# A change to a kernel

A Trainium2 kernel in raw Bass. Each change is traced through the code before it is run; then its result is given, and at the end why.

## The inputs

From the reference program:

~~~python
kernel_name = 'mk_prb_d1_jaxref_r8_654f49'
~~~

The reference program's inputs, by name, type and shape:

~~~text
L0_attn_x: float32 [2, 1024, 128]
L0_attn_Wq: float32 [128, 128]
L0_attn_Wk: float32 [128, 128]
L0_attn_Wv: float32 [128, 128]
L0_attn_Wo: float32 [128, 128]
L0_attn_lambda_q1: float32 [8]
L0_attn_lambda_k1: float32 [8]
L0_attn_lambda_q2: float32 [8]
L0_attn_lambda_k2: float32 [8]
L0_ffn_W1: float32 [128, 32]
L0_ffn_b1: float32 [32]
L0_ffn_W2: float32 [32, 8]
L0_ffn_b2: float32 [8]
L0_ffn_Wa: float32 [8, 128, 512]
L0_ffn_Wb: float32 [8, 512, 128]
~~~

## The kernel

This version passes the check below. Parts that the changes do not touch are left out, as marked.

~~~python
from contextlib import ExitStack
import math
import numpy as np
import concourse.bass as bass
from concourse import mybir
ALU = mybir.AluOpType
ACT = mybir.ActivationFunctionType
F32 = mybir.dt.float32
F32R = mybir.dt.float32r
I32 = mybir.dt.int32
AX = mybir.AxisListType
P = 128
BATCH, SEQ = 2, 1024
TOKENS = BATCH * SEQ
TILES = TOKENS // P
TB = SEQ // P
BANK = 512
CHUNKS = TOKENS // BANK
CB = SEQ // BANK
HEADS, SUBHEADS, DQ, DV = 8, 16, 8, 16
# ... lines 21 to 25 left out
QUAD = 32
GJ = P // QUAD
GB = SUBHEADS // GJ
GROUPS = BATCH * GB
PROD_ROWS = 3 * DQ
MAX_ROW = PROD_ROWS
ZONES, TOP_K, FF, ROUTER = 8, 3, 512, 32
FC = FF // P
PICKS = TOP_K * BATCH
UZ = CB * FC
UNITS = PICKS * UZ
H_LEAD = 3
H_BUFS = 4
ROT_BUFS = 6
WARM_UP = 30
STEPS = SEQ // BANK * TB
# ... lines 42 to 50 stand in the diff
NB = BANK // QUAD
HALF_U = NB * DV
# ... lines 53 to 83 stand in the diff
HEADS_BANK = RING + (0,)
# ... lines 85 to 92 stand in the diff
    return slice(QUAD * j, QUAD * (j + 1))
def build(nc, x, wqkv, wo, lam, w1, b1, w2, b2, wa, wb, consts, tables, out):
    with ExitStack() as ctx:
        def sem(name):
            return ctx.enter_context(nc.semaphore(name))
        ps = ctx.enter_context(nc.psum_tensor("ps", [P, 8, BANK], F32))
        base = (nc.sbuf_base + 31) // 32 * 32
        ctx.enter_context(nc.sbuf_tensor("arena", [P, ARENA // 4], F32))
        def region(start, *parts):
            at, made = start, []
            for name, shape, dt in parts:
                made.append(nc.alloc_sbuf_tensor_at(name, shape, dt, offset=base + at))
# ... lines 105 to 117 stand in the diff
            ("ss", [P, CHUNKS, QUAD], F32), ("sd", [P, CHUNKS, QUAD], F32), ("sums", [P, CHUNKS], F32), ("pooled", [P, BATCH], F32), ("hid", [ROUTER, BATCH], F32), ("rt", [BATCH, 256], F32),
# ... lines 119 to 126 stand in the diff
            ("rope", [P, 2, BANK], F32))
        (ropeH, ropeL, w_in, wH, wL), r3 = region(
            r2, ("ropeH", [P, 2, SEQ], F32R), ("ropeL", [P, 2, SEQ], F32R),
            ("w_in", [P, 5, P], F32), ("wH", [P, 5, P], F32R), ("wL", [P, 5, P], F32R))
        (zT, Vg), r3b = region(
            r2, ("zT", [P, TOKENS], F32), ("Vg", [P, 2, TB, 2, QUAD], F32))
        (wa_raw, wb_raw, waH, waL, wb_f, h, rot), r4 = region(
            r3, ("wa_raw", [P, 2, FF], F32), ("wb_raw", [P, 2, FF], F32),
# ... lines 135 to 143 stand in the diff
        ident = cst[:, C_ID:C_ID + P]
# ... lines 145 to 159 stand in the diff
        zeros_done, warm, mv_done, sd_done, shift_done, xn_done, xa_done = sem("zeros_done"), sem("warm"), sem("mv_done"), sem("sd_done"), sem("shift_done"), sem("xn_done"), sem("xa_done")
        xt_done, xh_done, xl_done, id_done = sem("xt_done"), sem("xh_done"), sem("xl_done"), sem("id_done")
        wh_done, w_split = sem("wh_done"), sem("w_split")
        proj_done, rot_done, rope_done, ropeh_done, ropel_done = (
            sem("proj_done"), sem("rot_done"), sem("rope_done"), sem("ropeh_done"), sem("ropel_done"))
        v_done, v_out = sem("v_done"), sem("v_out")
        sums_done, pool_done, hid_ps, hid_sb, logit_ps, negl, expl, wsel, wb_ps, wbc_done = (
            sem("sums_done"), sem("pool_done"), sem("hid_ps"), sem("hid_sb"), sem("logit_ps"),
            sem("negl"), sem("expl"), sem("wsel"), sem("wb_ps"), sem("wbc_done"))
        pick_done = sem("pick_done")
# ... lines 170 to 177 stand in the diff
        st_done = [sem("st_first"), sem("st_second")]
        exp_done, e_free, vg_done, a_out, at_done, rsum_done, u_free = (
            sem("exp_done"), sem("e_free"), sem("vg_done"), sem("a_out"),
            sem("at_done"), sem("rsum_done"), sem("u_free"))
        heads_ps, sq_done, ss_done, std_done, rcp_done, rms_done, an_done, ant_done, o_ps, o_done = (
            sem("heads_ps"), sem("sq_done"), sem("ss_done"), sem("std_done"), sem("rcp_done"), sem("rms_done"),
            sem("an_done"), sem("ant_done"), sem("o_ps"), sem("o_done"))
        block = ctx.enter_context(nc.Block())
        @block.sync
        def _(sp):
            for b in range(BATCH):
                sp.dma_start(X[:, b * TB:(b + 1) * TB, :],
# ... lines 190 to 214 stand in the diff
                return sp.value_load(pick[b:b + 1, place:place + 1], min_val=0, max_val=ZONES - 1)
            def raw_load(e, zone):
                sp.sem_inc(sp_waited, 1)
                sp.dma_start(wa_raw[:, e % 2, :], wa[zone]).then_inc(raw_in[e % 2], 16)
                sp.dma_start(wb_raw[:, e % 2, :], wb[zone]).then_inc(raw_in[e % 2], 16)
            def raw_next(e):
                sp.wait_ge(wa_split, e + 1)
                sp.sem_inc(sp_waited, 1)
                sp.wait_ge(wb_done, e + 1)
# ... lines 224 to 232 stand in the diff
                sp.wait_ge(slot_read, half_slot(hx) + 1)
                for part, row in ((maxH, MAX_ROW), (maxL, MAX_ROW + 1)):
                    dst = Q[row:P:QUAD, i % KQ_BUFS, half * BANK:(half + 1) * BANK].bitcast(F32)
                    sp.dma_start(dst.rearrange("j (t c) -> j t c", c=P), part[:, half, :].bitcast(F32)).then_inc(qmax_in, 16)
                sp.wait_ge(qmax_in, 32 * (hx + 1))
                sp.sem_inc(sp_waited, 1)
            scratch(0)
            sp.wait_ge(scr_out, 48)
            scratch(1)
            sp.wait_ge(pick_done, 2)
# ... lines 243 to 255 stand in the diff
            sp.wait_ge(scr_out, 48 * 3)
            raw_next(1)
            scratch(3)
            sp.wait_ge(scr_out, 48 * 4)
# ... lines 260 to 275 stand in the diff
                sp.dma_start(out[c * BANK:(c + 1) * BANK, :].rearrange("(n p) d -> p n d", p=P),
                             RES[:, c * FC:(c + 1) * FC, :]).then_inc(out_done, 16)
            sp.wait_ge(out_done, 16 * CHUNKS)
        @block.gpsimd
# ... lines 280 to 287 stand in the diff
            def wa_zone(e):
                par = e % 2
                pool.wait_ge(raw_in[par], 32 * (e // 2 + 1))
                if e >= 2:
                    pool.wait_ge(g1_done, UZ * (e - 1))
                    pool.sem_inc(pool_waited, 1)
# ... lines 294 to 297 left out
            for m in range(2 * BATCH * CB):
                n, c = m // CB, m % CB
                pool.wait_ge(rot_done, 2 * (m + 1))
                if m >= 2:
                    pool.wait_ge(ropel_done, m - 1)
                nc.gpsimd.tensor_tensor(rope[:, m % 2, :], rot[:, m % ROT_BUFS, 0, :], rot[:, m % ROT_BUFS, 1, :],
# ... lines 304 to 310 stand in the diff
                                      rope[:, m % 2, :]).then_inc(ropeh_done, 1)
                pool.wait_ge(ropeh_done, m + 1)
                nc.gpsimd.tensor_tensor(ropeL[:, n % 2, c * BANK:(c + 1) * BANK], rope[:, m % 2, :],
                                        ropeH[:, n % 2, c * BANK:(c + 1) * BANK],
                                        ALU.subtract).then_inc(ropel_done, 1)
# ... lines 316 to 318 left out
            for e in range(3, PICKS):
                wa_zone(e)
            pool.wait_ge(scr_out, 48 * 2 * BATCH)
            def v_group(i, par):
                pool.sem_inc(pool_waited, 1)
                nc.gpsimd.tensor_copy(Vg[:, par].rearrange("p a h d -> p (a h d)"),
                                      V1[:, bass.ts(i, TB * 2 * QUAD)]).then_inc(vg_done, 1)
            pool.wait_ge(v_out, CHUNKS)
            v_group(0, 0)
            v_group(1, 1)
            pool.sem_inc(u_free, 2)
            for a in range(2 * GROUPS - 1):
                th = a % 2
                pool.wait_ge(rsum_done, a + 1)
                nc.gpsimd.tensor_tensor(
                    U[:, bass.ts(a, HALF_U)].rearrange("p (k c) -> p k c", c=DV), products(th),
                    rsum[:, th, :].unsqueeze(2).broadcast_to([P, NB, DV]), ALU.mult).then_inc(u_free, 1)
# ... lines 336 to 339 left out
        def _(act):
# ... lines 341 to 343 left out
            act.wait_ge(fills, 1)
            nc.scalar.activation(lt[:, 7:8], eps[:], ACT.Sqrt).then_inc(warm, 1)
            for b in range(BATCH):
                act.wait_ge(mv_done, TB * (b + 1))
                nc.scalar.activation(rstd[:, b * TB:(b + 1) * TB], mv[:, b * TB:(b + 1) * TB, 1], ACT.Sqrt,
# ... lines 349 to 352 left out
            for c in range(CHUNKS):
                if c < BATCH:
                    act.wait_ge(shift_done, c + 1)
                    for n in range(c * TB + FC, (c + 1) * TB):
                        nc.scalar.activation(XN[:, n, :], X[:, n, :], ACT.Identity, scale=rstd[:, n:n + 1],
                                             bias=shift[:, n:n + 1]).then_inc(xa_done, 1)
                act.wait_ge(xt_done, c + 1)
                nc.scalar.activation(xnH[:, c * BANK:(c + 1) * BANK], ps[:, c, :], ACT.Copy).then_inc(xh_done, 1)
            nc.scalar.activation(identR[:], ident, ACT.Copy).then_inc(id_done, 1)
            def values_out(c):
                act.wait_ge(v_done, c + 1)
                for k in range(FC):
                    last = nc.scalar.activation(
# ... lines 366 to 372 stand in the diff
            nc.scalar.activation(hid[:], ps[0:ROUTER, 7, 8:8 + BATCH], ACT.Tanh, bias=b1_in[:, 0:1]).then_inc(hid_sb, 1)
            act.wait_ge(lam_ps, 1)
            nc.scalar.activation(lam_e[:], ps[:, 7, 32:34], ACT.Exp).then_inc(lam_exp, 1)
            values_out(1)
            act.wait_ge(negl, 1)
            nc.scalar.activation(rt[:, 8:16], ps[0:BATCH, 7, 16:16 + ZONES], ACT.Exp, bias=rt[:, 0:1]).then_inc(expl, 1)
            for c in range(2, CHUNKS):
                values_out(c)
            def gelu(n):
                act.wait_ge(g1_done, n + 1)
                act.wait_ge(hs_free, n + 1)
                nc.scalar.activation(h[:, n % H_BUFS, :], ps[:, 6 + n % 2, :], ACT.Gelu_apprx_tanh).then_inc(gelu_done, 1)
            def sums_copy(c):
                act.wait_ge(hs_free, H_BUFS + sum_steps(c))
                nc.scalar.activation(zT[:, c * BANK:(c + 1) * BANK], ps[:, c, :], ACT.Copy).then_inc(z_out, 1)
            for n in range(UNITS):
                gelu(n)
                for c in range(CHUNKS - 1):
                    if n == sum_steps(c) + 2:
                        act.wait_ge(scr_out, 48 * 2 * BATCH)
                        sums_copy(c)
            nc.scalar.activation(lt[:, 6:7], eps[:], ACT.Exp).then_inc(warm, 1)
# ... lines 395 to 407 left out
            def roots(c, end):
                act.wait_ge(ss_done, end)
                nc.scalar.activation(sd[:, c:end, :], ss[:, c:end, :], ACT.Sqrt, scale=1.0 / DV,
                                     bias=epsc[:, 0:1]).then_inc(std_done, 1)
            def evacuate(a, th):
                act.wait_ge(e_free, 2 + TB * (a + 1))
                act.wait_ge(u_free, a + 1)
                nc.scalar.activation(A[:, th, :], ps[:, B_PV, :], ACT.Copy).then_inc(a_out, 1)
# ... lines 416 to 431 left out
        def _(dve):
# ... lines 433 to 437 left out
            nc.vector.memset(Q[:, 1, 0:BANK].bitcast(F32), 0.0).then_inc(zeros_done, 1)
            for b in range(BATCH):
                dve.wait_ge(x_in[b], 16)
                for n in range(b * TB, (b + 1) * TB):
                    last = nc.vector.bn_stats(stats[:, n, :], X[:, n, :])
# ... lines 443 to 458 left out
            for c in range(CHUNKS):
                dve.wait_ge(xh_done, c + 1)
                nc.vector.tensor_tensor(xnL[:, c * BANK:(c + 1) * BANK], ps[:, c, :],
                                        xnH[:, c * BANK:(c + 1) * BANK], ALU.subtract).then_inc(xl_done, 1)
                nc.vector.tensor_reduce(sums[:, c:c + 1], ps[:, c, :], AX.X, ALU.add).then_inc(sums_done, 1)
            dve.wait_ge(s_in, 16 * 6)
            nc.vector.tensor_tensor(lam_p[:], lam_in[:, 0:4:2], lam_in[:, 1:4:2], ALU.mult).then_inc(lam_prod, 1)
            dve.wait_ge(sums_done, CHUNKS)
            link(nc.vector.tensor_tensor(pooled[:], sums[:, 0:CHUNKS:CB], sums[:, 1:CHUNKS:CB], ALU.add))
            nc.vector.tensor_scalar(pooled[:], pooled[:], 1.0 / SEQ, None, ALU.mult).then_inc(pool_done, 1)
            dve.wait_ge(tab_in, 16)
            def rotary(m):
                kind, c = (m // CB) % 2, m % CB
# ... lines 472 to 481 left out
            def wb_zone(e):
                par = e % 2
                dve.wait_ge(raw_in[par], 32 * (e // 2 + 1))
                if e >= 2:
                    dve.wait_ge(hs_free, H_BUFS + UZ * (e - 1))
# ... lines 487 to 489 left out
            nc.vector.tensor_reduce(rt[:, 0:1], ps[0:BATCH, 7, 16:16 + ZONES], AX.X, ALU.max,
                                    negate=True).then_inc(negl, 1)
# ... lines 492 to 510 left out
            place = cst[0:BATCH, C_PLACE:C_PLACE + TOP_K * ZONES].rearrange("b (r e) -> b r e", e=ZONES)
            zone = cst[0:BATCH, C_ZONE:C_ZONE + TOP_K * ZONES].rearrange("b (r e) -> b r e", e=ZONES)
            link(nc.vector.tensor_tensor(at, rt[:, 24:32].unsqueeze(1).broadcast_to([BATCH, TOP_K, ZONES]), place,
# ... lines 514 to 516 left out
            link(nc.vector.tensor_reduce(rt[:, 35:35 + TOP_K], both[:, 1], AX.X, ALU.add))
            nc.vector.tensor_scalar(pick[:], rt[:, 35:35 + TOP_K], ZONES - 1.0, None, ALU.min).then_inc(pick_done, 1)
            link(nc.vector.tensor_tensor(both[:, 0], at, rt[:, 16:24].unsqueeze(1).broadcast_to([BATCH, TOP_K, ZONES]),
                                         ALU.mult))
            link(nc.vector.tensor_reduce(rt[:, 32:32 + TOP_K], both[:, 0], AX.X, ALU.add))
            link(nc.vector.tensor_reduce(rt[:, 3:4], rt[:, 32:32 + TOP_K], AX.X, ALU.add))
            link(nc.vector.reciprocal(rt[:, 4:5], rt[:, 3:4]))
            nc.vector.tensor_scalar(rt[:, 48:48 + TOP_K], rt[:, 32:32 + TOP_K], rt[:, 4:5], None,
                                    ALU.mult).then_inc(wsel, 1)
            rotary(4)
            dve.wait_ge(wb_ps, 1)
            nc.vector.tensor_copy(wbc[:], ps[:, 7, 64:64 + PICKS]).then_inc(wbc_done, 1)
            dve.wait_ge(wbc_done, 1)
            rotary(5)
# ... lines 531 to 543 stand in the diff
                nc.vector.tensor_copy(maxH[:, hx % 2, :], ps[0:16, bank, 0:P]).then_inc(maxh_done, 1)
# ... lines 545 to 568 stand in the diff
                                                ALU.subtract, ALU.subtract))
            link(nc.vector.tensor_scalar(ab, nl, -1.0, None, ALU.mult))
            link(nc.vector.tensor_tensor(ab, ab, nl, ALU.max))
            link(nc.vector.tensor_scalar(ab, ab, 1.0, None, ALU.add))
# ... lines 573 to 575 left out
            link(nc.vector.tensor_scalar(epsc[:], c2, EPS, SQRT_LEAST, ALU.mult, ALU.max))
            link(nc.vector.tensor_scalar(limit[:], c2, FLT_MAX, None, ALU.mult))
            link(nc.vector.tensor_tensor(nlc, nl, cc, ALU.mult))
            link(nc.vector.tensor_scalar(comb[:], cst[:, C_E0:C_E0 + 2 * QUAD], cc, None, ALU.mult))
            nc.vector.scalar_tensor_tensor(comb[:], cst[:, C_E1:C_E1 + 2 * QUAD], nlc, comb[:],
# ... lines 581 to 598 stand in the diff
                else:
                    dve.wait_ge(at_done, 2 * a + 2)
                    nc.vector.reciprocal(rsum[:, th, :],
                                         AT[:, th, :].rearrange("p (k c) -> p k c", c=QUAD)[:, :, DV]).then_inc(rsum_done, 1)
            def normalise_last():
                a = 2 * GROUPS - 1
                dve.wait_ge(rsum_done, a + 1)
                nc.vector.tensor_tensor(U[:, a * HALF_U:].rearrange("p (k c) -> p k c", c=DV), products(1),
                                        rsum[:, 1, :].unsqueeze(2).broadcast_to([P, NB, DV]), ALU.mult).then_inc(u_free, 1)
            def square_sums(c):
                dve.wait_ge(sq_done, c + 1)
                nc.vector.tensor_reduce(ss[:, c, :], sq[c % 2].rearrange("p (n v) -> p n v", v=DV), AX.X,
                                        ALU.add).then_inc(ss_done, 1)
            def shares(c, end):
                last_one = int(end == CHUNKS)
                dve.wait_ge(std_done, last_one + 1)
                nc.vector.reciprocal(sd[:, c:end, :], sd[:, c:end, :]).then_inc(rcp_done, 1)
                dve.wait_ge(rcp_done, last_one + 1)
                nc.vector.scalar_tensor_tensor(sd[:, c:end, :], ss[:, c:end, :], limit[:, 0:1], sd[:, c:end, :],
                                               ALU.is_le, ALU.mult).then_inc(rms_done, 1)
# ... lines 619 to 633 stand in the diff
                    square_sums(0)
                    square_sums(1)
            square_sums(2)
            for part in range(3):
                query_rows(2 * GROUPS - 1, 1, part)
            normalise_last()
            shares(0, CHUNKS - 1)
# ... lines 641 to 643 left out
            shares(CHUNKS - 1, CHUNKS)
# ... lines 645 to 647 left out
        def _(pe):
            mm = nc.tensor.matmul
            def keep_warm(n):
                for _ in range(n):
                    mm(ps[:, 7, :], Q[:, 1, 0:P], Q[:, 1, 0:BANK], start=True, stop=True)
# ... lines 653 to 655 left out
            for c in range(CHUNKS):
                pe.wait_ge(xa_done if c % CB else xn_done, FC * (c // CB + 1))
                for k in range(FC):
                    last = nc.tensor.transpose(ps[:, c, k * P:(k + 1) * P], XN[:, c * FC + k, :], ident)
                last.then_inc(xt_done, 1)
# ... lines 661 to 667 left out
            def project(k):
                m, r = k // 2, k % 2
                kind, c = (m // CB) % 2, (m // (2 * CB)) * CB + m % CB
# ... lines 671 to 676 left out
            def values(c):
                pe.wait_ge(sums_done, c + 1)
                for k in range(FC):
                    t = slice((c * FC + k) * P, (c * FC + k + 1) * P)
                    last = three(ps[:, c, k * P:(k + 1) * P], xnH[:, t], xnL[:, t], wH[:, 4, :], wL[:, 4, :], True, True)
                last.then_inc(v_done, 1)
# ... lines 683 to 689 left out
            mm(ps[0:ROUTER, 7, 8:8 + BATCH], w1_in[:], pooled[:], start=True, stop=True).then_inc(hid_ps, 1)
# ... lines 691 to 693 left out
            mm(ps[:, 7, 32:34], cst[0:DQ, C_ONE:C_ONE + P], lam_p[:], start=True, stop=True).then_inc(lam_ps, 1)
            pe.wait_ge(lam_exp, 1)
            mm(ps[0:BATCH, 7, 16:16 + ZONES], hid[:], w2_in[:], start=True, stop=False)
            mm(ps[0:BATCH, 7, 16:16 + ZONES], cst[0:1, C_ONE:C_ONE + BATCH], b2_in[:], start=False,
# ... lines 698 to 704 left out
            for b in range(BATCH):
                last = mm(ps[:, 7, 64 + b * TOP_K:64 + (b + 1) * TOP_K], cst[0:BATCH, C_SEL + b * P:C_SEL + (b + 1) * P],
                          rt[:, 48:48 + TOP_K], start=True, stop=True)
            last.then_inc(wb_ps, 1)
            project(11)
# ... lines 710 to 722 stand in the diff
                c, f, par = chunk(n), n % FC, n // UZ % 2
                t = slice(c * BANK, (c + 1) * BANK)
                f = slice(f * P, (f + 1) * P)
                three(ps[:, 6 + n % 2, :], waH[:, par, f], waL[:, par, f], xnH[:, t], xnL[:, t],
                      True, True).then_inc(g1_done, 1)
            def second(n):
                f = n % FC
                end = n // UZ % TOP_K == TOP_K - 1 and f == FC - 1
                mm(ps[:, chunk(n), :], wb_f[:, n // UZ % 2, f * P:(f + 1) * P], h[:, n % H_BUFS, :], start=False, stop=end,
                   skip_group_check=True).then_inc(hs_free, 1)
            for k in range(13, 16):
                project(k)
            pe.wait_ge(rot_done, 12)
            pe.wait_ge(wa_split, 1)
            first(0)
            pe.wait_ge(wbc_done, 1)
# ... lines 739 to 753 stand in the diff
                    pe.wait_ge(qmax_in, 32 * (hx - 1))
# ... lines 755 to 773 stand in the diff
                    pe.wait_ge(comb_done, 1)
                    pe.wait_ge(slot_read, SLOTS)
                for g in range(GB):
                    a, rows = 2 * (b * GB + g) + th, 2 * QUAD * (g % 2)
                    pe.wait_ge(u_free, 2 + a + 1)
                    o = ps[rows:rows + 2 * QUAD, HEADS_BANK[c], :].rearrange("p (k r c) -> p k r c", r=2, c=DV)
                    last = mm(o[:, :, g // 2, :], comb[:], U[:, a * HALF_U:(a + 1) * HALF_U], start=True, stop=True)
                last.then_inc(heads_ps, 1)
# ... lines 782 to 788 stand in the diff
                for k in range(GJ):
                    j = PLACE[k]
                    last = mm(ps[QUAD * j:QUAD * (j + 1), B_PV, :], Vg[:, par, st, j // 2, :], E[:, s % 2, k, :],
# ... lines 792 to 800 stand in the diff
                        pe.wait_ge(wa_split, a // UZ + 1)
                    pe.wait_ge(gelu_done, n + H_LEAD - 1)
                    first(a)
# ... lines 804 to 877 stand in the diff
def feature_order():
    e = np.arange(P).reshape(2, 2, 2, DV)
    return e.transpose(1, 2, 0, 3).reshape(P)
def shape_constants():
# ... lines 882 to 884 left out
    for j in range(GJ):
        for i in range(QUAD):
            c[QUAD * j + i, (C_E0 if j % 2 == 0 else C_E1) + (j // 2) * QUAD + i] = 1
    for b in range(BATCH):
        c[b, C_SEL + b * P:C_SEL + (b + 1) * P] = 1
    c[0:BATCH, C_PLACE:C_ZONE] = np.repeat(np.arange(TOP_K), ZONES)
    c[0:BATCH, C_ZONE:C_ONE] = np.tile(np.arange(ZONES), TOP_K)
    c[0:BATCH, C_TRI:C_TRI + 64] = (np.arange(ZONES)[None, :] < np.arange(ZONES)[:, None]).reshape(-1)
    c[:, C_ONE:] = 1
    inv_freq = np.float32(1) / np.float32(10000) ** (np.arange(0, DQ, 2, dtype=np.float32) / np.float32(DQ))
    pos = np.arange(SEQ, dtype=np.float32)
# ... lines 896 to 932 left out
~~~

## The check

Each version is built for the chip and then run in the instruction-level simulator with its race detector on. The run must end, and the outputs must be finite and agree with the reference within bounds. A version can fail by a data race, a semaphore race, a deadlock, NaN or inf, wrong values, a read of memory that it has not written, or a refusal by the build. The simulator fills memory that was never written with NaN and refuses most reads of bytes that still belong to an earlier tile.

## Change 1, to the kernel above

~~~diff
--- before.py
+++ after.py
@@ -42,9 +42,9 @@
 ALL_STEPS = GROUPS * STEPS
 UG = TB * GJ
 ALL_UNITS = GROUPS * UG
-ALL_PAIRS = ALL_UNITS // 2
+QUADS = 2 * GROUPS * TB
 KQ_BUFS = 3
-LEAD_STEPS = tuple(range(3, 22)) + (22, 24, 26, 28) + tuple(range(30, 47, 2))
+LEAD_STEPS = tuple(n for n in range(UNITS) if n % 4 < 3)
 LEAD = len(LEAD_STEPS)
 SLOTS = 2 * ALL_UNITS + 2 * GROUPS
 MAX_STEPS = 116
@@ -53,31 +53,34 @@
 ARENA = 206 * 1024
 C_ID, C_E0, C_E1, C_SEL, C_TRI, C_PLACE, C_ZONE, C_ONE, C_END = 0, 128, 192, 256, 512, 576, 600, 624, 752
 RING, B_PV = (4, 5, 7), 6
-def unit_slot(o):
-    return 2 * o + max(0, (o // 2 - 1) // 8)
+def quad_slot(t):
+    return 4 * t + max(0, (t - 1) // 8)
 def half_slot(hx):
     return min(33 * hx + 36, SLOTS - 1)
-def lead_ring(q):
-    if q >= LEAD:
+def lead_ring(t):
+    if t >= LEAD:
         return RING
-    n = LEAD_STEPS[q]
-    return (4, 5, 2, 3) if n < 22 else (4, 5) if n < 30 else (4, 5, 0, 1)
+    n = LEAD_STEPS[t]
+    return (4, 5, 2, 3) if n < 22 else (4, 5, 3, 0) if n < 26 else (4, 5, 0, 1)
 def ring_tables():
     banks, before, last = [], [], {}
-    for q in range(ALL_PAIRS):
-        extra = (q % 8 == 0 and q > 0) + (q == ALL_PAIRS - 1)
+    for t in range(QUADS):
+        extra = (t % 8 == 0 and t > 0) + (t == QUADS - 1)
         for _ in range(4 + extra):
-            bank = min(lead_ring(q), key=lambda b: last.get(b, -1))
+            bank = min(lead_ring(t), key=lambda b: last.get(b, -1))
             before.append(last.get(bank))
             last[bank] = len(banks)
             banks.append(bank)
     return banks, before
 SLOT_BANK, SLOT_BEFORE = ring_tables()
 assert len(SLOT_BANK) == SLOTS
-def last_lead_slot(banks):
-    return max(x for x in range(unit_slot(2 * LEAD)) if SLOT_BANK[x] in banks)
-def half_pairs(s):
-    return 2 * LEAD + min(2 * (ALL_PAIRS - LEAD), -(-(s + 1) * 2 * (ALL_PAIRS - LEAD) // MAX_STEPS))
+def last_lead_slot(banks, steps=UNITS):
+    quads = sum(n < steps for n in LEAD_STEPS)
+    return max(x for x in range(quad_slot(quads)) if SLOT_BANK[x] in banks)
+def max_slots(s):
+    def up_to(n):
+        return 4 * LEAD + min(4 * (QUADS - LEAD), -(-n * 4 * (QUADS - LEAD) // MAX_STEPS))
+    return [divmod(x, 4) for x in range(up_to(s), up_to(s + 1))]
 HEADS_AT = (MAX_STEPS + 2, MAX_STEPS + 3, ALL_STEPS - 3)
 PLACE = (0, 2, 1, 3)
 TAIL_ORDER = (0, 1, 3, 2)
@@ -85,8 +88,6 @@
 O_BANK = (1, 2, 3, B_PV)
 def proj_bank(k):
     return 4 + (k % 3 if k < 14 else k % 2)
-def back_bank(c):
-    return c if c < CHUNKS - 1 else B_PV
 def sum_steps(c):
     return UZ * TOP_K * (c // CB + 1) - FC * (CB - 1 - c % CB)
 def strip(j):
@@ -105,13 +106,13 @@
                 at += (4 * math.prod(shape[1:]) + 31) // 32 * 32
             return made, at
         (X, cst, wo_in, identR, XN, V1, xnH, xnL, Q, K, lam_in, w1_in, b1_in, w2_in, b2_in, eps, stats, mv, rstd, shift,
-         ss, sd, sums, pooled, hid, rt, wbc, pick, lam_p, lam_e, lt, epsc, limit, lnt, comb, part_max, neg_max, maxH, maxL, maxones), r1 = region(
+         ss, sd, sums, pooled, hid, rt, wbc, pick, lam_p, lam_e, lt, epsc, limit, lnt, comb, part_max, neg_max, maxH, maxL), r1 = region(
             0,
             ("X", [P, TILES, P], F32), ("cst", [P, C_END], F32), ("wo_in", [P, P], F32),
             ("identR", [P, P], F32R), ("XN", [P, TILES, P], F32),
             ("V", [P, GROUPS * TB * 2 * QUAD], F32),
             ("xnH", [P, TOKENS], F32R), ("xnL", [P, TOKENS], F32R),
-            ("Q", [P, KQ_BUFS, SEQ], F32R), ("K", [P, KQ_BUFS, 2, SEQ], F32R),
+            ("Q", [P, KQ_BUFS, SEQ], F32R), ("K", [P, KQ_BUFS, SEQ], F32R),
             ("lam_in", [DQ, 4], F32), ("w1_in", [P, ROUTER], F32), ("b1_in", [ROUTER, 1], F32),
             ("w2_in", [ROUTER, ZONES], F32), ("b2_in", [1, ZONES], F32), ("eps", [P, 1], F32),
             ("stats", [P, TILES, 6], F32), ("mv", [P, TILES, 2], F32), ("rstd", [P, TILES], F32), ("shift", [P, TILES], F32),
@@ -119,8 +120,7 @@
             ("wbc", [P, PICKS], F32), ("pick", [BATCH, TOP_K], I32), ("lam_p", [DQ, 2], F32), ("lam_e", [P, 2], F32),
             ("lt", [P, 8], F32), ("epsc", [P, 1], F32), ("limit", [P, 1], F32), ("lnt", [P, 2, TB], F32), ("comb", [P, 2 * QUAD], F32),
             ("part_max", [P, 2, 16, 2], F32), ("neg_max", [P, 2, 16], F32),
-            ("maxH", [16, 2, P], F32R), ("maxL", [16, 2, P], F32R),
-            ("maxones", [2, SEQ], F32R))
+            ("maxH", [16, 2, P], F32R), ("maxL", [16, 2, P], F32R))
         (tab, rope), r2 = region(
             r1,
             ("tab", [P, 4, SEQ], F32),
@@ -135,9 +135,9 @@
             ("waH", [P, 2, FF], F32R), ("waL", [P, 2, FF], F32R),
             ("wb_f", [P, 2, FF], F32), ("h", [P, H_BUFS, BANK], F32),
             ("rot", [P, ROT_BUFS, 2, BANK], F32))
-        (E, A, AT, rsum, U), r4b = region(
+        (E, A, AT, rsum, An, AnT, U), r4b = region(
             r3, ("E", [P, 2, GJ, BANK], F32), ("A", [P, 2, BANK], F32), ("AT", [P, 2, BANK], F32),
-            ("rsum", [P, 2, NB], F32),
+            ("rsum", [P, 2, NB], F32), ("An", [P, TILES, P], F32), ("AnT", [P, TOKENS], F32),
             ("U", [P, 2 * GROUPS * HALF_U], F32))
         assert r3b <= r3 and max(r4, r4b) <= ARENA, (ARENA, r1, r2, r3, r4, r4b)
         V = V1[:].rearrange("p (g t h d) -> p g t h d", g=GROUPS, t=TB, h=2)
@@ -145,15 +145,15 @@
         ones = cst[:, C_ONE:C_ONE + P]
         RES = XN
         sq = [V1[:, k * BANK:(k + 1) * BANK] for k in range(2)]
-        k_scr = nc.dram_tensor("k_scr", (GROUPS, GJ, PROD_ROWS, SEQ), F32, kind="Internal").ap()
+        k_scr = nc.dram_tensor("k_scr", (GROUPS, P, SEQ), F32, kind="Internal").ap()
         q_scr = nc.dram_tensor("q_scr", (GROUPS, P, SEQ), F32, kind="Internal").ap()
         def products(th):
             return AT[:, th, :].rearrange("p (k c) -> p k c", c=QUAD)[:, :, 0:DV]
         x_in = [sem(f"x_in{b}") for b in range(BATCH)]
         c_in, w_arr, s_in, tab_in = sem("c_in"), sem("w_arr"), sem("s_in"), sem("tab_in")
         raw_in = [sem(f"raw_in{i}") for i in range(2)]
-        scr_out, zero_out, ones_in, qmax_in, out_done = (
-            sem("scr_out"), sem("zero_out"), sem("ones_in"), sem("qmax_in"), sem("out_done"))
+        scr_out, fill_out, qmax_in, out_done = (
+            sem("scr_out"), sem("fill_out"), sem("qmax_in"), sem("out_done"))
         kq_in = [sem(f"kq_in{i}") for i in range(KQ_BUFS)]
         sp_waited, pool_waited = sem("sp_waited"), sem("pool_waited")
         fills, fills2 = sem("fills"), sem("fills2")
@@ -170,8 +170,7 @@
         lam_prod, lam_ps, lam_exp, comb_done = sem("lam_prod"), sem("lam_ps"), sem("lam_exp"), sem("comb_done")
         dch = sem("dch")
         wah_done, wa_split, wb_done = sem("wah_done"), sem("wa_split"), sem("wb_done")
-        g1_done, gelu_done, hs_free, z_out, zt_done, res_done = (
-            sem("g1_done"), sem("gelu_done"), sem("hs_free"), sem("z_out"), sem("zt_done"), sem("res_done"))
+        g1_done, gelu_done, hs_free, z_out = sem("g1_done"), sem("gelu_done"), sem("hs_free"), sem("z_out")
         slot_made = [sem(f"made{j}") for j in range(GJ)]
         half_made, slot_read, neg_done, maxh_done = (
             sem("half_made"), sem("slot_read"), sem("neg_done"), sem("maxh_done"))
@@ -190,25 +189,21 @@
                              x[b * SEQ:(b + 1) * SEQ, :].rearrange("(n p) d -> p n d", p=P)).then_inc(x_in[b], 16)
             for dst, src in ((w1_in, w1), (b1_in, b1), (w2_in, w2), (b2_in, b2), (lam_in, lam), (wo_in, wo)):
                 sp.dma_start(dst[:], src).then_inc(s_in, 16)
+            def fill_rows(scr, part):
+                for half in range(2):
+                    sp.dma_start(scr[half * GB:(half + 1) * GB].rearrange("g (j s r) t -> (g j) s r t", j=GJ, r=DQ)[:, 3],
+                                 part[:, 1, :].bitcast(F32)).then_inc(fill_out, 16)
             sp.wait_ge(fills2, 1)
-            for half in range(2):
-                sp.dma_start(q_scr[half * GB:(half + 1) * GB].rearrange("g (j s r) t -> (g j) s r t", j=GJ, r=DQ)[:, 3],
-                             ropeL[:, 1, :].bitcast(F32)).then_inc(zero_out, 16)
-            sp.wait_ge(fills, 3)
-            for v in range(2):
-                for r in (MAX_ROW, MAX_ROW + 1):
-                    for buf in range(KQ_BUFS):
-                        sp.dma_start(K[QUAD * v + r:P:P // 2, buf, v, :].bitcast(F32),
-                                     maxones[0:2, :].bitcast(F32)).then_inc(ones_in, 16)
+            fill_rows(q_scr, ropeL)
+            sp.wait_ge(fills2, 2)
+            fill_rows(k_scr, ropeH)
             def scratch(n):
                 b, kind = n // 2, n % 2
                 sp.wait_ge(ropel_done, CB * (n + 1))
                 for part, places in ((ropeH, ((0, 1), (0, 2))[kind]), (ropeL, ((2,), (1,))[kind])):
                     for s in places:
-                        if kind:
-                            dst = k_scr[b * GB:(b + 1) * GB].rearrange("g j (s r) t -> (g j) s r t", r=DQ)[:, s]
-                        else:
-                            dst = q_scr[b * GB:(b + 1) * GB].rearrange("g (j s r) t -> (g j) s r t", j=GJ, r=DQ)[:, s]
+                        dst = (q_scr, k_scr)[kind][b * GB:(b + 1) * GB].rearrange(
+                            "g (j s r) t -> (g j) s r t", j=GJ, r=DQ)[:, s]
                         sp.dma_start(dst, part[:, n % 2, :].bitcast(F32)).then_inc(scr_out, 16)
             def picked(e):
                 b, place = e // TOP_K, e % TOP_K
@@ -224,9 +219,7 @@
                 raw_load(e + 2, zones[e + 2])
             def kq_load(i):
                 sp.sem_inc(sp_waited, 1)
-                for j in range(GJ):
-                    sp.dma_start(K[QUAD * j:QUAD * j + PROD_ROWS, i % KQ_BUFS, j % 2, :].bitcast(F32),
-                                 k_scr[i, j]).then_inc(kq_in[i % KQ_BUFS], 16)
+                sp.dma_start(K[:, i % KQ_BUFS, :].bitcast(F32), k_scr[i]).then_inc(kq_in[i % KQ_BUFS], 16)
                 sp.dma_start(Q[:, i % KQ_BUFS, :].bitcast(F32), q_scr[i]).then_inc(kq_in[i % KQ_BUFS], 16)
             def max_rows(hx):
                 i, half = hx // 2, hx % 2
@@ -243,13 +236,12 @@
             zones = [picked(0), picked(1)]
             raw_load(0, zones[0])
             raw_load(1, zones[1])
-            zones += [picked(e) for e in range(2, PICKS)]
-            sp.wait_ge(zero_out, 32)
-            sp.sem_inc(sp_waited, 1)
-            sp.wait_ge(ones_in, 16 * 4 * KQ_BUFS)
+            sp.wait_ge(fill_out, 64)
             sp.sem_inc(sp_waited, 1)
             sp.wait_ge(scr_out, 48 * 2)
-            for i in range(KQ_BUFS):
+            kq_load(0)
+            zones += [picked(e) for e in range(2, PICKS)]
+            for i in range(1, KQ_BUFS):
                 kq_load(i)
             raw_next(0)
             scratch(2)
@@ -260,16 +252,16 @@
             raw_next(2)
             max_rows(0)
             raw_next(3)
-            for hx in range(1, 3):
+            for hx in range(1, 4):
                 max_rows(hx)
-            for i, halves in zip(range(KQ_BUFS, GROUPS), ((3, 4), (5, 6), (7,), (8, 9), (10,))):
+            for i, halves in zip(range(KQ_BUFS, GROUPS), ((4, 5), (6,), (7, 8), (9,), (10, 11))):
                 for hx in halves:
                     max_rows(hx)
                 sp.wait_ge(st_done[0], 2 * STEPS * (i - KQ_BUFS + 1))
                 sp.sem_inc(sp_waited, 1)
                 sp.wait_ge(st_done[1], 2 * STEPS * (i - KQ_BUFS + 1))
                 kq_load(i)
-            for hx in range(11, 2 * GROUPS):
+            for hx in range(12, 2 * GROUPS):
                 max_rows(hx)
             for k, c in enumerate(TAIL_ORDER):
                 sp.wait_ge(o_done, k + 1)
@@ -280,8 +272,7 @@
         def _(pool):
             nc.gpsimd.memset(eps[:], EPS).then_inc(fills, 1)
             nc.gpsimd.memset(ropeL[:, 1, :].bitcast(F32), 0.0).then_inc(fills2, 1)
-            nc.gpsimd.memset(maxones[:].bitcast(F32), 1.0).then_inc(fills, 1)
-            nc.gpsimd.memset(K[:].bitcast(F32), 0.0).then_inc(fills, 1)
+            nc.gpsimd.memset(ropeH[:, 1, :].bitcast(F32), 1.0).then_inc(fills2, 1)
             nc.gpsimd.memset(V1[:], 1.0).then_inc(fills2, 1)
             pool.wait_ge(wh_done, 1)
             nc.gpsimd.tensor_tensor(wL[:], w_in[:], wH[:], ALU.subtract).then_inc(w_split, 1)
@@ -304,7 +295,7 @@
                                         ALU.add).then_inc(rope_done, 1)
                 pool.wait_ge(rope_done, m + 1)
                 if n == 1 and c == 0:
-                    pool.wait_ge(zero_out, 32)
+                    pool.wait_ge(fill_out, 64)
                 if n >= 2:
                     pool.wait_ge(scr_out, 48 * (n - 1))
                 nc.gpsimd.tensor_copy(ropeH[:, n % 2, c * BANK:(c + 1) * BANK],
@@ -366,7 +357,7 @@
                         V[:, c // CB * GB:(c // CB + 1) * GB, (c % CB) * FC + k, :, 0:DV],
                         ps[:, c, k * P:(k + 1) * P].rearrange("p (g h d) -> p g h d", g=GB, h=2), ACT.Copy)
                 last.then_inc(v_out, 1)
-            act.wait_ge(fills2, 2)
+            act.wait_ge(fills2, 3)
             values_out(0)
             act.wait_ge(hid_ps, 1)
             act.wait_ge(s_in, 16 * 6)
@@ -531,13 +522,22 @@
             wb_zone(0)
             for m in range(6, 8):
                 rotary(m)
-            def reduce_bank(q, sh, u):
-                o = 2 * q + u
-                k, half = o % UG, q // TB % 2
-                col = PLACE[k % GJ] * FC + k // GJ % FC
-                dve.wait_ge(slot_made[PLACE[k % GJ]], q // 2 * 2 + sh + 1)
-                nc.vector.tensor_reduce(part_max[:, half, col, sh:sh + 1], ps[:, SLOT_BANK[unit_slot(2 * q) + 2 * sh + u], :],
-                                        AX.X, ALU.max).then_inc(slot_read, 1)
+            def reduce_slot(t, k):
+                tile, sh, j = t // 2, t % 2, PLACE[k]
+                dve.wait_ge(slot_made[j], t + 1)
+                nc.vector.tensor_reduce(part_max[:, tile // FC % 2, j * FC + tile % FC, sh:sh + 1],
+                                        ps[:, SLOT_BANK[quad_slot(t) + k], :], AX.X, ALU.max).then_inc(slot_read, 1)
+                if k < GJ - 1:
+                    return
+                if t % TB == TB - 1:
+                    hx = t // TB
+                    dve.wait_ge(slot_read, quad_slot(t) + 4)
+                    nc.vector.tensor_reduce(neg_max[:, hx % 2, :], part_max[:, hx % 2, :, :], AX.X, ALU.max,
+                                            negate=True).then_inc(neg_done, 1)
+                if t % TB == 0 and t:
+                    max_split(t // TB - 1)
+                if t == QUADS - 1:
+                    max_split(2 * GROUPS - 1)
             def max_split(hx):
                 bank = SLOT_BANK[half_slot(hx)]
                 dve.wait_ge(half_made, hx + 1)
@@ -545,24 +545,6 @@
                 dve.wait_ge(maxh_done, hx + 1)
                 nc.vector.tensor_tensor(maxL[:, hx % 2, :], ps[0:16, bank, 0:P], maxH[:, hx % 2, :],
                                         ALU.subtract).then_inc(slot_read, 1)
-            def half_pair(q, sh):
-                for u in range(2):
-                    reduce_bank(q, sh, u)
-                if sh and q % TB == TB - 1:
-                    hx = q // TB
-                    dve.wait_ge(slot_read, unit_slot(2 * q) + 4)
-                    nc.vector.tensor_reduce(neg_max[:, hx % 2, :], part_max[:, hx % 2, :, :], AX.X, ALU.max,
-                                            negate=True).then_inc(neg_done, 1)
-                if sh and q % TB == 0 and q:
-                    max_split(q // TB - 1)
-                if sh and q == ALL_PAIRS - 1:
-                    max_split(2 * GROUPS - 1)
-            def residual(c):
-                r = slice(c * FC, (c + 1) * FC)
-                dve.wait_ge(zt_done, c + 1)
-                nc.vector.tensor_tensor(RES[:, r, :].rearrange("p n d -> p (n d)"), ps[:, back_bank(c), :],
-                                        X[:, r, :].rearrange("p n d -> p (n d)"),
-                                        ALU.add).then_inc(res_done if c < CHUNKS - 1 else a_out, 1)
             dve.wait_ge(lam_exp, 1)
             nl, ab, cc, c2, nlc = (lt[:, k:k + 1] for k in range(5))
             link(nc.vector.scalar_tensor_tensor(nl, lam_e[:, 1:2], LAMBDA_INIT, lam_e[:, 0:1],
@@ -581,18 +563,13 @@
                                            ALU.mult, ALU.add).then_inc(comb_done, 1)
             for n in range(UNITS):
                 if n in LEAD_STEPS:
-                    for sh in range(2):
-                        half_pair(LEAD_STEPS.index(n), sh)
+                    for k in range(GJ):
+                        reduce_slot(LEAD_STEPS.index(n), k)
                 if n % UZ == 2 and n // UZ + 1 < PICKS:
                     wb_zone(n // UZ + 1)
-                for c in range(CB):
-                    if n == sum_steps(c) + 4:
-                        residual(c)
-            for c in range(CB, CHUNKS):
-                residual(c)
             def query_rows(a, th, part):
                 if part == 0:
-                    dve.wait_ge(a_out, a + 2)
+                    dve.wait_ge(a_out, a + 1)
                 if part < 2:
                     h = slice(part * BANK // 2, (part + 1) * BANK // 2)
                     nc.vector.transpose(AT[:, th, h], A[:, th, h]).then_inc(at_done, 1)
@@ -619,15 +596,15 @@
                 dve.wait_ge(rms_done, last_one + 1)
             def normalise(c, count):
                 nc.vector.scalar_tensor_tensor(
-                    X[:, c * FC:(c + 1) * FC, :].rearrange("p n (h v) -> p (n h) v", v=DV),
+                    An[:, c * FC:(c + 1) * FC, :].rearrange("p n (h v) -> p (n h) v", v=DV),
                     ps[:, HEADS_BANK[c], :].rearrange("p (n v) -> p n v", v=DV), 1.0 - LAMBDA_INIT,
                     sd[:, c, :].unsqueeze(2).broadcast_to([P, QUAD, DV]), ALU.mult, ALU.mult).then_inc(an_done, 1)
                 dve.wait_ge(an_done, count)
-                nc.vector.transpose(zT[:, c * BANK:(c + 1) * BANK],
-                                    X[:, c * FC:(c + 1) * FC, :].rearrange("p n d -> p (n d)")).then_inc(ant_done, 1)
+                nc.vector.transpose(AnT[:, c * BANK:(c + 1) * BANK],
+                                    An[:, c * FC:(c + 1) * FC, :].rearrange("p n d -> p (n d)")).then_inc(ant_done, 1)
             for s in range(ALL_STEPS):
-                for hp in range(half_pairs(s - 1), half_pairs(s)):
-                    half_pair(hp // 2, hp % 2)
+                for t, k in max_slots(s):
+                    reduce_slot(t, k)
                 if s >= TB and s % TB < 3:
                     query_rows(s // TB - 1, (s // TB - 1) % 2, s % TB)
                 if s == HEADS_AT[1] + 2:
@@ -710,13 +687,12 @@
             project(12)
             pe.wait_ge(v_out, CHUNKS)
             pe.wait_ge(id_done, 1)
-            def start_sums(b):
-                for c in range(b * CB, (b + 1) * CB):
-                    t = slice(c * BANK, (c + 1) * BANK)
-                    mm(ps[:, c, :], identR[:], xnH[:, t], start=True, stop=False, skip_group_check=True)
-                    last = mm(ps[:, c, :], identR[:], xnL[:, t], start=False, stop=False, skip_group_check=True)
-                return last
-            start_sums(0).then_inc(hs_free, H_BUFS)
+            def start_sum(c):
+                t = slice(c * BANK, (c + 1) * BANK)
+                mm(ps[:, c, :], identR[:], xnH[:, t], start=True, stop=False, skip_group_check=True)
+                return mm(ps[:, c, :], identR[:], xnL[:, t], start=False, stop=False, skip_group_check=True)
+            start_sum(0)
+            start_sum(1).then_inc(hs_free, H_BUFS)
             def chunk(n):
                 return CB * (n // (UZ * TOP_K)) + n % UZ // FC
             def first(n):
@@ -739,15 +715,11 @@
             first(1)
             pe.wait_ge(gelu_done, 1)
             first(2)
-            def back(c):
-                pe.wait_ge(z_out, c + 1)
-                for k in range(FC):
-                    last = nc.tensor.transpose(ps[:, back_bank(c), k * P:(k + 1) * P],
-                                               zT[:, (c * FC + k) * P:(c * FC + k + 1) * P], ident)
-                last.then_inc(zt_done, 1)
             def ring_free(x):
                 if SLOT_BEFORE[x] is not None:
                     pe.wait_ge(slot_read, SLOT_BEFORE[x] + 1)
+                elif SLOT_BANK[x] < CB:
+                    pe.wait_ge(z_out, SLOT_BANK[x] + 1)
             def half_transpose(hx):
                 x = half_slot(hx)
                 if hx >= 2:
@@ -755,19 +727,16 @@
                 pe.wait_ge(neg_done, hx + 1)
                 ring_free(x)
                 nc.tensor.transpose(ps[0:16, SLOT_BANK[x], 0:P], neg_max[:, hx % 2, :], ident).then_inc(half_made, 1)
-            def pair_slot(q, sh, u):
-                o = 2 * q + u
-                x, k, g = unit_slot(2 * q) + 2 * sh + u, o % UG, o // UG
-                j = PLACE[k % GJ]
-                rows = strip(j)
-                if k == 0 and sh == 0:
-                    pe.wait_ge(kq_in[g % KQ_BUFS], 16 * (GJ + 1) * (g // KQ_BUFS + 1))
+            def max_slot(t, k):
+                tile, sh, j = t // 2, t % 2, PLACE[k]
+                g, x = tile // TB, quad_slot(t) + k
+                if tile % TB == 0 and sh == 0 and k == 0:
+                    pe.wait_ge(kq_in[g % KQ_BUFS], 32 * (g // KQ_BUFS + 1))
                 ring_free(x)
-                mm(ps[:, SLOT_BANK[x], :], Q[rows, g % KQ_BUFS, k // GJ * P:(k // GJ + 1) * P],
-                   K[rows, g % KQ_BUFS, j % 2, sh * BANK:(sh + 1) * BANK],
-                   start=True, stop=True).then_inc(slot_made[j], 1)
-                if u and sh and q % TB == 0 and q:
-                    half_transpose(q // TB - 1)
+                mm(ps[:, SLOT_BANK[x], :], Q[strip(j), g % KQ_BUFS, tile % TB * P:(tile % TB + 1) * P],
+                   K[strip(j), g % KQ_BUFS, sh * BANK:(sh + 1) * BANK], start=True, stop=True).then_inc(slot_made[j], 1)
+                if k == GJ - 1 and t % TB == 0 and t:
+                    half_transpose(t // TB - 1)
             def heads_sum(c):
                 b, th = c // CB, c % CB
                 if c == 0:
@@ -782,7 +751,7 @@
             def score(n, k):
                 g, th, st, j = n // STEPS, n // TB % 2, n % TB, PLACE[k]
                 rows, buf = strip(j), g % KQ_BUFS
-                mm(ps[:, k, :], K[rows, buf, j % 2, st * P:(st + 1) * P], Q[rows, buf, th * BANK:(th + 1) * BANK],
+                mm(ps[:, k, :], K[rows, buf, st * P:(st + 1) * P], Q[rows, buf, th * BANK:(th + 1) * BANK],
                    start=True, stop=True).then_inc(st_done[k // 2], 1)
             def probs_v(s, par):
                 st = s % TB
@@ -792,9 +761,10 @@
                               start=(st == 0), stop=(st == TB - 1), skip_group_check=True)
                 last.then_inc(e_free, 1)
             for n in range(UNITS):
-                if n == UZ * TOP_K:
-                    pe.wait_ge(slot_read, last_lead_slot((2, 3)) + 1)
-                    start_sums(1)
+                for c in range(CB, CHUNKS):
+                    if n == UZ * TOP_K + (c - CB) * FC:
+                        pe.wait_ge(slot_read, last_lead_slot((c,)) + 1)
+                        start_sum(c)
                 a = n + H_LEAD
                 if a < UNITS:
                     if a % UZ == 0:
@@ -804,74 +774,69 @@
                 if n == LEAD_STEPS[0]:
                     pe.wait_ge(rot_done, 4 * BATCH * CB)
                 if n in LEAD_STEPS:
-                    if lead_ring(LEAD_STEPS.index(n))[-1] == 1:
-                        pe.wait_ge(res_done, CB)
-                    for sh in range(2):
-                        for u in range(2):
-                            pair_slot(LEAD_STEPS.index(n), sh, u)
+                    for k in range(GJ):
+                        max_slot(LEAD_STEPS.index(n), k)
                 if n % UZ == 0:
                     pe.wait_ge(wb_done, n // UZ + 1)
                 pe.wait_ge(gelu_done, n + 1)
                 second(n)
-                for c in range(CHUNKS - 1):
-                    if n == sum_steps(c) + 2:
-                        back(c)
             pe.wait_ge(qmax_in, 32)
             pe.wait_ge(slot_read, last_lead_slot((0, 1)) + 1)
             pe.sem_inc(e_free, 2)
             score(0, 0)
             score(0, 1)
             pe.wait_ge(z_out, CHUNKS)
-            pe.wait_ge(res_done, CHUNKS - 1)
             score(0, 2)
             score(0, 3)
-            pe.wait_ge(gelu_done, UNITS)
-            back(CHUNKS - 1)
             for s in range(ALL_STEPS):
                 nxt = s + 1
-                made = [(hp // 2, hp % 2) for hp in range(half_pairs(s - 1), half_pairs(s))]
-                if made:
-                    pair_slot(*made[0], 0)
+                made = max_slots(s)
+                for t, k in made[:1]:
+                    max_slot(t, k)
                 if nxt < ALL_STEPS:
                     if nxt % TB == 0:
                         pe.wait_ge(qmax_in, 32 * (nxt // TB + 1))
                     pe.wait_ge(exp_done, 2 * s + 1)
+                    score(nxt, 0)
                     score(nxt, 1)
-                    score(nxt, 0)
-                if made:
-                    pair_slot(*made[0], 1)
+                for t, k in made[1:2]:
+                    max_slot(t, k)
                 if nxt < ALL_STEPS:
                     pe.wait_ge(exp_done, 2 * s + 2)
                     score(nxt, 2)
                     score(nxt, 3)
-                for q, sh in made[1:]:
-                    for u in range(2):
-                        pair_slot(q, sh, u)
+                for t, k in made[2:]:
+                    max_slot(t, k)
                 if s == MAX_STEPS:
                     half_transpose(2 * GROUPS - 1)
                 if s in HEADS_AT:
                     heads_sum(HEADS_AT.index(s))
                 if s % STEPS == 0:
                     pe.wait_ge(vg_done, s // STEPS + 1)
-                if s % TB == 0:
-                    pe.wait_ge(a_out, s // TB + 1)
+                if s == 0:
+                    pe.wait_ge(gelu_done, UNITS)
+                elif s % TB == 0:
+                    pe.wait_ge(a_out, s // TB)
                 pe.wait_ge(exp_done, 2 * s + 2)
                 probs_v(s % STEPS, s // STEPS % 2)
             def residual(c):
-                mm(ps[:, O_BANK[c], :], ident, RES[:, c * FC:(c + 1) * FC, :].rearrange("p n d -> p (n d)"),
+                mm(ps[:, O_BANK[c], :], ident, X[:, c * FC:(c + 1) * FC, :].rearrange("p n d -> p (n d)"),
                    start=True, stop=False, skip_group_check=True)
+                for k in range(FC):
+                    mm(ps[:, O_BANK[c], k * P:(k + 1) * P], zT[:, (c * FC + k) * P:(c * FC + k + 1) * P], ident,
+                       start=False, stop=False, skip_group_check=True)
             def product(c, count):
                 pe.wait_ge(ant_done, count)
                 for k in range(FC):
-                    last = mm(ps[:, O_BANK[c], k * P:(k + 1) * P], zT[:, (c * FC + k) * P:(c * FC + k + 1) * P],
+                    last = mm(ps[:, O_BANK[c], k * P:(k + 1) * P], AnT[:, (c * FC + k) * P:(c * FC + k + 1) * P],
                               wo_in[:], start=False, stop=k == FC - 1, skip_group_check=True)
                 last.then_inc(o_ps, 1)
             pe.wait_ge(exp_done, 2 * ALL_STEPS)
-            for c in range(2):
-                residual(c)
+            residual(0)
             heads_sum(3)
+            residual(1)
             residual(2)
-            pe.wait_ge(a_out, 2 * GROUPS + 1)
+            pe.wait_ge(a_out, 2 * GROUPS)
             residual(3)
             for k, c in enumerate(TAIL_ORDER):
                 product(c, k + 1)
~~~

### Trace

1. Hunks in order.
 - Constants: `QUADS`=128, `LEAD_STEPS` = n%4<3 over 48 (36 quads, formerly started at n=3), `quad_slot`, `lead_ring`, `max_slots`; `back_bank` removed.
 - SBUF: `K` loses its v axis, `maxones` gone, `An`/`AnT` added.
 - DRAM: `k_scr` becomes (GROUPS, P, SEQ).
 - Semaphores: `fill_out` replaces `zero_out`/`ones_in`; `zt_done`/`res_done` removed.
 - SP: `fill_rows`, one K DMA in `kq_load`, `kq_load(0)` earlier, new `max_rows` schedule.
 - Pool: `ropeH` filled with 1.0. ACT: `fills2` wait 2 to 3.
 - DVE: `reduce_slot`; `residual` removed; `a_out` waits drop by 1; `An`/`AnT` in `normalise`.
 - PE: `start_sum(c)`, z_out in `ring_free`, `max_slot`, step loop, `residual` as matmuls.

2. Slot numbering. `quad_slot(t)`=4t+max(0,(t-1)//8): t=0→0, t=8→32, t=9→37, t=48→197, t=127→523. `ring_tables` adds one slot after t=8,16,…,120 and after 127: 512+15+1=528=`SLOTS`. `half_slot(0)`=36=`quad_slot(8)`+4, `half_slot(5)`=201=`quad_slot(48)`+4, `half_slot(15)`=527. The numbering agrees.

3. K fill. Are K rows 24..31 written before use? `fill_rows(k_scr, ropeH)` waits `fills2` 2 and writes s=3 of every group with ones; SP waits `fill_out` 64 (four DMAs of 16) before `kq_load(0)`. Q rows 26..31 are zero, rows 24 and 25 become the maxima, so the ones contribute nothing else. Pool overwrites `ropeH[:, 1]` only after `fill_out` 64. The fill is ordered. The V1 memset is now the third `fills2`, which ACT's wait of 3 matches.

4. Space. K shrinks by 12 KiB and `maxones` by 4 KiB, while `An`+`AnT` add 16 KiB in a union: r4b−r3 = 16384+4096+4096+128+8192+8192+16384 = 57472 against r4−r3 = 53248. The net change is a decrease, so the ARENA assertion is not threatened.

5. Lead start at n=0. Is kq_in[0] reachable? PE waits `rot_done` 16 at n=0, given by DVE's rotary(0..7) before its own unit loop, then `kq_in[0]` 32, given by `kq_load(0)` after `scr_out` 96 and two picks. Neither needs a later unit of PE. Banks 2 and 3 were emptied by `values_out`, and PE waited `v_out` CHUNKS. It closes.

6. Bank 0 in the ring. At n=22 the ring is (4,5,3,0). First use of bank 0 has SLOT_BEFORE None, so `pe.wait_ge(z_out, 1)`. ACT copies chunk 0 after gelu(22), needing hs_free 24, i.e. second(19), already issued. PE has by then waited gelu_done 24 for first(25), which follows that copy on ACT. Closed. `start_sum(2)` at n=24 and `start_sum(3)` at n=28 wait for the last lead slot in their own bank; bank 3 leaves the ring at n=26.

7. Does `max_rows(0)` overwrite Q rows still used by max slots? It waits slot_read 37, so t=0..8 are reduced; half 0 covers tiles 0..3, t=0..7. Later quads of the group read columns 512 on. No overlap.

8. SP schedule against the group loads. New code: `for hx in range(1, 4): max_rows(hx)`, then `zip(range(KQ_BUFS, GROUPS), ((4, 5), (6,), (7, 8), (9,), (10, 11)))`. For i=3 SP runs max_rows(4), max_rows(5), waits st_done[0] and st_done[1] ≥ 32, then `kq_load(3)`.
 Question: can max_rows(5) finish before group 3 is loaded? It waits `sp.wait_ge(slot_read, half_slot(hx) + 1)`, i.e. 202.

9. Who raises slot_read to 202? Only `reduce_slot` and `max_split`, one each per slot. Slot 201 is the half slot of hx=5: `if t % TB == 0 and t: max_split(t // TB - 1)` calls max_split(5) at t=48, after k=3. It also waits half_made 6, produced by `half_transpose(t // TB - 1)` inside max_slot(48, 3).

10. What does max_slot(48, 0) need? tile=24, tile%8=0, sh=0, k=0, g=24//8=3: `pe.wait_ge(kq_in[g % KQ_BUFS], 32 * (g // KQ_BUFS + 1))` = kq_in[0] ≥ 64. `kq_load(0)` contributed 32 (two DMAs of 16); the other 32 come only from `kq_load(3)`, which stands after max_rows(5) on SP.

11. Count at the blockage. Quads 0..47 with their half slots fill slots 0..196, so slot_read tops out at 197, short of 202. PE reaches t=48 in the step loop: `max_slots(15)` starts at 144+ceil(15·368/116)=144+48=192, which is (48, 0). PE stops at s=15 as made[0]; DVE stops at reduce_slot(48, 0) on slot_made; SP stops at slot_read 202. The cycle is SP → DVE → PE → SP.

12. Can another path break it? Is the old schedule subject to the same? It ran (3, 4) before load 3 and hx=5 after it. In general hx=2i−1 is transposed at t=16i, the first quad of group i, so only hx ≤ 2i−2 may precede `kq_load(i)`. Here i=3 has 5 > 4. The others: i=4 reaches 6 ≤ 6, i=5 reaches 8 ≤ 8, i=6 reaches 9 ≤ 10, i=7 reaches 11 ≤ 12. Only i=3 violates it, and each queue waits in program order.

13. Remaining places. PE's removed `a_out` offset matches DVE's `a_out, a + 1` and ACT's one increment per `evacuate`. The first PV at s=0 waits gelu_done UNITS so bank 6 is free of GELU reads. `residual` matmuls read X, which `normalise` no longer overwrites. Nothing here fails earlier than s=15.

14. Forecast: the wait cycle of steps 8 to 11 is met on every schedule, at step 15 of the attention loop, before any output is stored. No earlier unordered access was found. The run is expected to stop with SP, PE and DVE waiting on one another.

Verdict before the run: it deadlocks (chance of passing: 3 in 100).

### Result

The version deadlocked.

~~~text
DeadlockException: Deadlock detected!
simulate(): machine quiescent with 18 timeline(s) still parked — deadlock:
  core 0 I-2222: parked on SemWait { wait: SyncWait { sync_type: semaphore, id: 162, ant_name: Some("made0"), wait_mode: sem_ge_imm, wait_value: Some(49), wait_reg: None }, receive_overhead_ns: 7 }
  core 0 I-294: parked on SemWait { wait: SyncWait { sync_type: semaphore, id: 167, ant_name: Some("slot_read"), wait_mode: sem_ge_imm, wait_value: Some(202), wait_reg: None }, receive_overhead_ns: 0 }
  core 0 I-4124: parked on SemWait { wait: SyncWait { sync_type: semaphore, id: 112, ant_name: Some("kq_in0"), wait_mode: sem_ge_imm, wait_value: Some(64), wait_reg: None }, receive_overhead_ns: 12 }
[cut]
~~~

## Trying a fix

Steps 8 to 12 found it. I-294 is SP's `slot_read` 202 wait in `max_rows(5)`, I-4124 is PE's `kq_in0` 64 wait for quad 48, and I-2222 is DVE's `made0` 49 wait. Half 5 must follow `kq_load(3)`.

~~~diff
--- before.py
+++ after.py
@@ -255,5 +255,5 @@
             for hx in range(1, 4):
                 max_rows(hx)
-            for i, halves in zip(range(KQ_BUFS, GROUPS), ((4, 5), (6,), (7, 8), (9,), (10, 11))):
+            for i, halves in zip(range(KQ_BUFS, GROUPS), ((4,), (5, 6), (7, 8), (9,), (10, 11))):
                 for hx in halves:
                     max_rows(hx)
~~~

Loads 3 to 7 now follow halves 4, 6, 8, 9 and 11, within the bound 2i-2. Load 3 needs the scores issued by s=14, and quad 48 comes at s=15. Half 5 is still stored before `half_transpose(7)` waits `qmax_in` 192 and before step 40 needs it. Space and counts do not change. The remaining risk is a later fault in the tail, in lines that the deadlock kept from running. Chance of passing: 85 in 100.

The patched version passed the check.

The run confirms that moving half 5 behind `kq_load(3)` ends the deadlock and that the rest passes the simulator's check; the patched version was not run on a chip. The patch cures the fault. It gives up only storing half 5 ahead of load 3, an order that could never complete, and keeps the rest of the change. The other entries already kept within 2i−2, so no other place needs mending.

## Why change 1 failed

The rule follows from the code: `half_transpose(2*i-1)` is issued at the first quad of group i, which itself waits for `kq_load(i)`. So only halves up to 2i−2 may stand before that load on SP. The kernel before the change kept to this, with `(3, 4)` before load 3 and half 5 after it.

A chip would hang too (not run): the Trainium skill's page on debugging hangs lists an unsatisfiable set of semaphore waits as a usual cause.

The trace in hindsight. The forecast was right. Steps 8 to 12 decided it, and they hold: the message prints the three waits of the cycle that they name. Step 5 leans on `rotary(0..3)` and step 13 on the calls of `evacuate`, both in left-out lines. The patched version's pass shows that the doubts weighed in steps 3 to 7 and 13 do not fail the simulator's check.

To carry over. When one queue both loads a ring buffer and performs work that waits on other queues that use the buffer, check for each load that no wait ordered before it depends on that load. Follow the program order of the other queues too: half 5 holds maxima of group 2, but its transpose stands on PE behind matmuls that read group 3.
